# Re-timing of the SP engine's DMA issue order in the FFN phase: input tile prefetches and output stores against the routing-weight loads

A Trainium2 kernel in raw Bass, reviewed for correctness before it was run.

## The reference

~~~python
import numpy as np
import jax
import jax.numpy as jnp
def _softmax(x, axis=-1):
    return jax.nn.softmax(x, axis=axis)
def _gelu(x):
    return jax.nn.gelu(x, approximate=True)
def _silu(x):
    return jax.nn.silu(x)
def _sigmoid(x):
    return jax.nn.sigmoid(x)
def _layernorm(x, axis=-1, eps=1e-05):
    m = jnp.mean(x, axis=axis, keepdims=True)
    v = jnp.var(x, axis=axis, keepdims=True)
    return (x - m) / jnp.sqrt(v + eps)
def _scatter_add(tgt, idx, src, axis=0):
    return tgt.at[idx].add(src)
def _segment_sum(src, seg, n):
    return jax.ops.segment_sum(src, seg, n)
kernel_name = 'mk_vit_tower_d1_tok_img768_r4_ec43dc'
def setup_inputs(seed: int=0):
    np.random.seed(seed)
    _w = jnp.asarray
    def _rec_inputs():
        import jax
        import jax.numpy as jnp
        _rk = jax.random.key(seed)
        x = -0.000147625 + 0.999875 * jax.random.normal(jax.random.fold_in(_rk, 1), (128, 12, 224, 224), jnp.float32)
        return x
    x = _rec_inputs()
    def _L0_tok_setup():
        import jax, jax.numpy as jnp
        import numpy as np
        IMG = 224
        PATCH = 16
        EMBED = 192
        C = 12
        B = 64
        key = jax.random.key(seed)
        k1, k2 = jax.random.split(key)
        x = jax.random.normal(k1, (B, C, IMG, IMG), dtype=jnp.float32)
        channel_weights = jax.random.normal(k2, (C, EMBED), dtype=jnp.float32)
        return {'x': x, 'channel_weights': channel_weights}
    _L0_tok_all = _L0_tok_setup()
    _L0_tok_in = {k: v for k, v in _L0_tok_all.items() if k in ('channel_weights',)}
    del _L0_tok_all
    def _L0_attn_setup():
        import jax, jax.numpy as jnp
        import numpy as np
        B, N, C = (64, 80, 192)
        NUM_HEADS = 12
        LENS_Z = 64
        SCALE = (C // NUM_HEADS) ** (-0.5)
        key = jax.random.key(seed)
        k1, k2, k3 = jax.random.split(key, 3)
        x = jax.random.normal(k1, (B, N, C), dtype=jnp.float32)
        proj_w = jax.random.normal(k2, (C, C), dtype=jnp.float32) * 0.02
        proj_b = jax.random.normal(k3, (C,), dtype=jnp.float32) * 0.02
        return {'x': x, 'proj_w': proj_w, 'proj_b': proj_b}
    _L0_attn_all = _L0_attn_setup()
    _L0_attn_in = {k: v for k, v in _L0_attn_all.items() if k in ('proj_w', 'proj_b')}
    del _L0_attn_all
    def _L0_ffn_setup():
        import jax, jax.numpy as jnp
        import numpy as np
        from jax import lax
        DIM = 192
        INTER = 128
        E = 8
        G = 4
        TOPK_G = 2
        TOPK = 2
        ROUTE_SCALE = 1.0
        def _gate(x2, gate_weight, gate_bias):
            T = x2.shape[0]
            scores = jax.nn.sigmoid(x2 @ gate_weight.T)
            s = scores + gate_bias
            sv = s.reshape(T, G, E // G)
            top2, _ = lax.top_k(sv, 2)
            group_scores = top2.sum(-1)
            _, gidx = lax.top_k(group_scores, TOPK_G)
            gmask = jnp.zeros((T, G), bool).at[jnp.arange(T)[:, None], gidx].set(True)
            masked = jnp.where(gmask[:, :, None], sv, -jnp.inf).reshape(T, E)
            _, idx = lax.top_k(masked, TOPK)
            w = jnp.take_along_axis(scores, idx, axis=1)
            w = w / (w.sum(-1, keepdims=True) + 1e-06) * ROUTE_SCALE
            return (w, idx)
        key = jax.random.key(seed)
        ks = jax.random.split(key, 9)
        s = 1.0 / np.sqrt(DIM)
        si = 1.0 / np.sqrt(INTER)
        return {'x': jax.random.normal(ks[0], (4, 1024, DIM), jnp.float32), 'gate_weight': jax.random.uniform(ks[1], (E, DIM), jnp.float32, -s, s), 'gate_bias': jnp.zeros((E,), jnp.float32), 'w1': jax.random.uniform(ks[2], (E, INTER, DIM), jnp.float32, -s, s), 'w2': jax.random.uniform(ks[3], (E, DIM, INTER), jnp.float32, -si, si), 'w3': jax.random.uniform(ks[4], (E, INTER, DIM), jnp.float32, -s, s), 'sw1': jax.random.uniform(ks[5], (INTER, DIM), jnp.float32, -s, s), 'sw2': jax.random.uniform(ks[6], (DIM, INTER), jnp.float32, -si, si), 'sw3': jax.random.uniform(ks[7], (INTER, DIM), jnp.float32, -s, s)}
    _L0_ffn_all = _L0_ffn_setup()
    _L0_ffn_in = {k: v for k, v in _L0_ffn_all.items() if k in ('gate_weight', 'gate_bias', 'w1', 'w2', 'w3', 'sw1', 'sw2', 'sw3')}
    del _L0_ffn_all
    return {'x': x, 'L0_tok_channel_weights': _L0_tok_in['channel_weights'], 'L0_attn_proj_w': _L0_attn_in['proj_w'], 'L0_attn_proj_b': _L0_attn_in['proj_b'], 'L0_ffn_gate_weight': _L0_ffn_in['gate_weight'], 'L0_ffn_gate_bias': _L0_ffn_in['gate_bias'], 'L0_ffn_w1': _L0_ffn_in['w1'], 'L0_ffn_w2': _L0_ffn_in['w2'], 'L0_ffn_w3': _L0_ffn_in['w3'], 'L0_ffn_sw1': _L0_ffn_in['sw1'], 'L0_ffn_sw2': _L0_ffn_in['sw2'], 'L0_ffn_sw3': _L0_ffn_in['sw3']}
def reference(x, L0_tok_channel_weights, L0_attn_proj_w, L0_attn_proj_b, L0_ffn_gate_weight, L0_ffn_gate_bias, L0_ffn_w1, L0_ffn_w2, L0_ffn_w3, L0_ffn_sw1, L0_ffn_sw2, L0_ffn_sw3):
    import jax
    import jax.numpy as jnp
    def _L0_tok_ref(x, channel_weights):
        import jax, jax.numpy as jnp
        import numpy as np
        IMG = 224
        PATCH = 16
        EMBED = 192
        C = 12
        B = 64
        Bb, Cc, H, W = x.shape
        K = PATCH
        n = H // K
        pooled = x.reshape(Bb, Cc, n, K, n, K).sum(axis=(3, 5))
        out = jnp.einsum('bcij,ce->bije', pooled, channel_weights)
        return out.reshape(Bb, n * n, EMBED)
    def _L0_attn_ref(x, proj_w, proj_b):
        import jax, jax.numpy as jnp
        import numpy as np
        B, N, C = (64, 80, 192)
        NUM_HEADS = 12
        LENS_Z = 64
        SCALE = (C // NUM_HEADS) ** (-0.5)
        q = x[:, :LENS_Z]
        k = x[:, LENS_Z:]
        v = k
        attn = jnp.einsum('bqc,bkc->bqk', q, k) * SCALE
        attn = jax.nn.softmax(attn, axis=-1)
        out = jnp.einsum('bqk,bkc->bqc', attn, v)
        out = jnp.transpose(out, (0, 2, 1)).reshape(out.shape[0], -1, C)
        out = out @ proj_w.T + proj_b
        return jnp.concatenate([out, k], axis=1)
    def _L0_ffn_ref(x, gate_weight, gate_bias, w1, w2, w3, sw1, sw2, sw3):
        import jax, jax.numpy as jnp
        import numpy as np
        from jax import lax
        DIM = 192
        INTER = 128
        E = 8
        G = 4
        TOPK_G = 2
        TOPK = 2
        ROUTE_SCALE = 1.0
        def _gate(x2, gate_weight, gate_bias):
            T = x2.shape[0]
            scores = jax.nn.sigmoid(x2 @ gate_weight.T)
            s = scores + gate_bias
            sv = s.reshape(T, G, E // G)
            top2, _ = lax.top_k(sv, 2)
            group_scores = top2.sum(-1)
            _, gidx = lax.top_k(group_scores, TOPK_G)
            gmask = jnp.zeros((T, G), bool).at[jnp.arange(T)[:, None], gidx].set(True)
            masked = jnp.where(gmask[:, :, None], sv, -jnp.inf).reshape(T, E)
            _, idx = lax.top_k(masked, TOPK)
            w = jnp.take_along_axis(scores, idx, axis=1)
            w = w / (w.sum(-1, keepdims=True) + 1e-06) * ROUTE_SCALE
            return (w, idx)
        B, S, D = x.shape
        x2 = x.reshape(-1, D)
        T = x2.shape[0]
        weights, indices = _gate(x2, gate_weight, gate_bias)
        cw = jnp.zeros((T, E), x.dtype).at[jnp.arange(T)[:, None], indices].add(weights)
        h1 = jnp.einsum('td,eid->tei', x2, w1)
        h3 = jnp.einsum('td,eid->tei', x2, w3)
        h = jax.nn.silu(h1) * h3
        y = jnp.einsum('tei,edi,te->td', h, w2, cw)
        z = jax.nn.silu(x2 @ sw1.T) * (x2 @ sw3.T) @ sw2.T
        return (y + z).reshape(B, S, D)
    h = _L0_tok_ref(x, L0_tok_channel_weights)
    h = h + _L0_attn_ref(_layernorm(h, axis=-1), L0_attn_proj_w, L0_attn_proj_b)
    h = h + _L0_ffn_ref(_layernorm(h, axis=-1), L0_ffn_gate_weight, L0_ffn_gate_bias, L0_ffn_w1, L0_ffn_w2, L0_ffn_w3, L0_ffn_sw1, L0_ffn_sw2, L0_ffn_sw3)
    return h
_drawn_inputs = setup_inputs
def setup_inputs(seed=0):
    import zlib
    import numpy as np
    out = dict(_drawn_inputs(seed))
    spreads = {'L0_ffn_gate_bias': (0.0, 0.8)}
    factors = {'L0_attn_proj_w': 8.0,
     'L0_attn_proj_b': 46.313,
     'L0_ffn_gate_weight': 8.0,
     'L0_ffn_w1': 8.0,
     'L0_ffn_w2': 8.0,
     'L0_ffn_w3': 8.0,
     'L0_ffn_sw1': 8.0,
     'L0_ffn_sw2': 8.0,
     'L0_ffn_sw3': 8.0}
    for name, (base, spread) in spreads.items():
        noise = np.random.default_rng([zlib.crc32(name.encode()), seed]).standard_normal(out[name].shape)
        drawn = base * np.exp(spread * noise) if base else spread * noise
        out[name] = jnp.asarray(drawn.astype(out[name].dtype))
    for name, factor in factors.items():
        out[name] = (out[name] * factor).astype(out[name].dtype)
    return out
~~~

## The kernel before

This version passed the check below.

Parts that the change does not touch are left out, as marked.

~~~python
import concourse.bass as bass
from concourse import mybir
from concourse.alu_op_type import AluOpType as ALU
from contextlib import ExitStack
F32 = mybir.dt.float32
BF16 = mybir.dt.bfloat16
F32R = mybir.dt.float32r
ACT = mybir.ActivationFunctionType
AX = mybir.AxisListType
NB, CH, IMG, PATCH = 128, 12, 224, 16
NP = IMG // PATCH
TOK, NQ, D = NP * NP, 64, 192
NK = TOK - NQ
NE, INTER = 8, 128
EX = NE + 1
EPS = 1e-5
GB = 16
NG = NB // GB
CG = 3
HALF = NP // 2
HT = HALF * NP
UNITS = 2 * GB
UC, XC = CH + 2, CH
SPL = 3
ROW = IMG * PATCH
TILES = CG * HALF
SLOTS = 2
CHUNKS = [(True, 0, 512), (True, 512, 512), (False, 0, 512), (False, 2048, 64)]
CHUNKS += [(False, 512 * i, 512) for i in (1, 2, 3)]
TT = [(n + 127) // 128 for _, _, n in CHUNKS]
QCH = 2
EVAC = [sum((t + 1) // 2 for t in TT[QCH:c + 1]) for c in range(len(TT))]
KPAD = 2176
NCH = len(CHUNKS)
STEPS = NCH * EX
GT = 8 + 17
CWCOL = 1024 + GB * NK
SHARE = {"dve": [(0, 5), (5, 9)], "act": [(9, 12), (12, NP)], "pool": None}
SHARE0 = {"dve": [(0, 8)], "act": [(8, 12)], "pool": (12, NP)}
POOL_MAX = 2
ROWS = 3
PLAN = {
    2: [("fin", 0)],
    3: [("tok", 0), ("V", 0)],
    4: [("stats", 0), ("pow", 0)],
    5: [("pow", 1)],
    6: [("stats2", 0), ("pow", 2)],
    7: [("pow", 3), ("PHT", 0), ("VHw", 0), ("Uw", 0)],
    8: [("PHT", 1), ("VHT", 0), ("Uw", 1)],
    9: [("S", 0), ("S", 1), ("Uw", 2)],
    11: [("S", 2), ("VHw", 1)],
    12: [("ET", 0), ("VHT", 1)],
    13: [("ET", 1), ("U", 0)],
    14: [("AH", 0), ("S", 3), ("S", 4)],
    16: [("S", 5), ("U", 1)],
    18: [("U", 2)],
    19: [("ET", 2), ("M", 0)],
    20: [("ET", 3), ("M", 1)],
    21: [("AH", 1), ("U", 3), ("U", 4)],
    22: [("U", 5), ("U", 6)],
    23: [("U", 7), ("M", 2)],
    24: [("M", 3), ("Xw", 0)],
    25: [("H", 0), ("Xw", 1)],
    26: [("H", 1), ("Xw", 2)],
    27: [("H", 2)],
    28: [("H", 3), ("H", 4)],
    29: [("H", 5)],
    30: [("H", 6), ("H", 7)],
    31: [("x2", 0), ("X", 0)],
    32: [("X", 1), ("X", 2)],
    33: [("x2", 1), ("X", 3)],
    34: [("x2", 2), ("X", 4)],
    35: [("X", 5)],
    36: [("XT", 0), ("XT", 1)],
    37: [("x2", 3), ("X", 6)],
    38: [("x2", 4), ("X", 7)],
    39: [("XT", 2)],
    40: [("XT", 3)],
    41: [("GQ", 0)],
    42: [("GQ", 1), ("keyG", 0)],
    43: [("keyG", 1), ("G", 0)],
    57: [("C", 0), ("C", 1)],
    58: [("C", 2), ("C", 6)],
    59: [("C", 3), ("C", 4), ("C", 5)],
}
A_FIRST = 2
GATES = 36
for _s in range(12):
    PLAN[45 + _s] = [("gate", n) for n in range(3 * _s, min(GATES, 3 * _s + 3))] + PLAN.get(45 + _s, [])
ITEMS = [it for s in sorted(PLAN) for it in PLAN[s]]
PE_KINDS = ("tok", "V", "PHT", "VHT", "S", "U", "ET", "AH", "M", "X", "H", "XT", "GQ", "G", "C")
DVE_KINDS = ("tok", "H", "AH", "XT")
ROUNDS = [it for it in ITEMS if it[0] in PE_KINDS]
NR = len(ROUNDS)
R = {it: i for i, it in enumerate(ROUNDS)}
BYDVE = [sum(1 for it in ROUNDS[:i + 1] if it[0] in DVE_KINDS) for i in range(NR)]
BYACT = [i + 1 - BYDVE[i] for i in range(NR)]
S_IMGS = [(0, 3), (3, 3), (6, 2), (8, 3), (11, 3), (14, 2)]
LINKS = 57
CW_RING = 7
CW_AHEAD = 5
CW_USES = NCH * NE
assert CW_USES % CW_RING == 0
LATE = {s: i for i, s in enumerate([4, 6, 8, 10, 12, 13, 16, 19, 22, 25, 29, 36, 38, 41, 46, 49, 52, 55, 58])}
EARLY = {0: 19, 1: 20}
POOL_TILES = TILES + len(LATE)
LATE0 = {s: i for i, s in enumerate([4, 6, 8, 10, 12, 14, 16, 18, 20, 22, 25, 28, 31, 34, 38, 44, 47, 50, 53])}
def items_at(step):
    return PLAN.get(step, [])
def share(g, t):
    return SHARE0 if pool_sums(g, t) else SHARE
def pool_sums(g, t):
    return g.k is None and g.off * TILES + t < POOL_TILES
def tiles_at(g, step, groups_left=2):
    found = []
    if groups_left >= 1 and step in EARLY:
        found.append((g.plus(1), EARLY[step]))
    late = LATE0 if g.off < 0 else LATE
    if groups_left >= 2 and step in late:
        found.append((g.plus(2), late[step]))
    return found
class G:
    def __init__(self, k, off):
        self.k, self.off = k, off
    def plus(self, n):
        return G(self.k, self.off + n)
    @property
    def par(self):
        return self.off % 2
    def num(self):
        return self.off if self.k is None else self.k * 2 + self.off
    def at(self, per_group, n):
        v = self.off * per_group + n
        return v if self.k is None else self.k * (2 * per_group) + v
    def slot(self, t):
        return (self.off * TILES + t) % SLOTS
    def landed(self, t):
        v = 16 * ((self.off * TILES + t) // SLOTS + 1)
        return v if self.k is None else self.k * (16 * 2 * TILES // SLOTS) + v
    def bank(self, r):
        return (self.off * NR + r) % 2
    def stored(self, c):
        def upto(g, c):
            n = 0
            for gg in range(g + 1):
                for cc in range(NCH if gg < g else c + 1):
                    if (gg + cc) % 2 == (g + c) % 2:
                        n += TT[cc]
            return n
        n = upto(self.off, c) * 16
        return n if self.k is None else self.k * (sum(TT) * 16) + n
    def before(self, c):
        return self.stored(c) - 16 * TT[c]
def wait(eng, sem, value):
    if not isinstance(value, int) or value > 0:
        eng.wait_ge(sem, value)
def build(nc, x, cw, proj_w, proj_b, gate_w, gate_b, w1, w2, w3, sw1, sw2, sw3, out):
    ctx = ExitStack()
    with ctx:
        def sb(name, shape, dt=F32):
            return ctx.enter_context(nc.sbuf_tensor(name, shape, dt))
        def sem(name):
            return ctx.enter_context(nc.semaphore(name))
# ... lines 164 to 189 left out
        HR = 3
        ffn = sb("ffn", [128, HR + 2 + CW_RING, 512])
        stage = sb("stage", [128, 2, 4, D])
        Ptok = sb("Ptok", [HT, UNITS, CH])
        V = sb("V", [HT, UNITS, CH + 1])
# ... lines 195 to 197 left out
        SPT = sb("SPT", [HT, UNITS, SPL, SPL, UC], BF16)
        PH = sb("PH", [HT, UNITS, 32])
        PHT = sb("PHT", [128, 2, 4, HT])
        VHT = sb("VHT", [128, 8, NQ])
# ... lines 202 to 210 left out
        silu = [ffn[:, HR + i, :] for i in range(2)]
        cwb = [ffn[:, HR + 2 + i, :] for i in range(CW_RING)]
        cw_rows = nc.dram_tensor("cw_rows", (2, NE, CWCOL), F32).ap()
        VHpad = attw[0:NQ, 0:1024].rearrange("p (b n) -> p b n", b=8)
        E = attw[0:NQ, 1024:1024 + 8 * TOK].rearrange("p (b n) -> p b n", b=8)
        ET = attw[0:HT, 1024 + 8 * TOK:].rearrange("p (u q) -> p u q", u=16)
# ... lines 217 to 227 left out
        WSP = tokT[0:CH, :, :].rearrange("p a b -> p (a b)")[:, 0:SPL * (2 * EX * INTER + NE)].rearrange(
            "p (s n) -> p s n", s=SPL)
        CSP = SPT[0:UC, :, :, :, :].rearrange("p a b c d -> p (a b c d)")[:, 0:SPL * D].rearrange("p (s n) -> p s n", s=SPL)
# ... lines 231 to 242 left out
        bank = [ctx.enter_context(nc.psum_tensor(f"bank{i}", [128, 512], F32)) for i in range(8)]
# ... lines 244 to 251 left out
        cw_out = [sem("cw_out_first"), sem("cw_out_rest")]
        cw_landed = [sem(f"cw_landed{i}") for i in range(CW_RING)]
        l2_step, evac_dve, evac_act = sem("l2_step"), sem("evac_dve"), sem("evac_act")
        out_stored = [sem(f"out_stored{i}") for i in range(2)]
# ... lines 256 to 272 left out
        PREP = [("CWcT", 0), ("CWcT", 1), ("G", 0), ("gate", 0), ("repG", 0), ("gate", 1)]
        PREP += [("W0", i) for i in range(5)] + [("W1", i) for i in range(5)]
        PREP += [("Wc", i) for i in range(5)] + [("w2", i) for i in range(5)] + [("proj", 0), ("proj", 1)]
        WCOLS = 2 * EX * INTER
        def tiles_after(r):
            return [t for t in range(TILES) if min(len(PREP) - 1, 3 + t * 4 // 3) == r]
        P_AT = {it: i for i, it in enumerate(PREP)}
        P_DVE = [kind in ("W0", "W1", "gate") or i % 2 == 0 for i, (kind, _) in enumerate(PREP)]
        P_DVE_N = [sum(P_DVE[:i + 1]) for i in range(len(PREP))]
        P_ACT_N = [i + 1 - P_DVE_N[i] for i in range(len(PREP))]
# ... lines 283 to 311 left out
        def _(sp):
            sp.dma_start(CWn, cw).then_inc(cw_in, 16)
            sp.wait_ge(const_done, 1)
            sp.dma_start(CW14[CH + 1:UC, :], proj_b.rearrange("(a d) -> a d", a=1)).then_inc(pb_in, 16)
            for k, (w, shared) in enumerate(((w1, sw1), (w3, sw3))):
                sp.dma_start(w13_nat[:, k * EX:k * EX + NE, :], w.rearrange("e i d -> i e d")).then_inc(w_in, 16)
                sp.dma_start(w13_nat[:, k * EX + NE, :], shared).then_inc(w_in, 16)
# ... lines 319 to 335 left out
            def load(g, t):
                for s in (dve_summed, act_summed):
                    wait(sp, s, g.at(TILES, t - SLOTS + 1))
                if pool_sums(g, t - SLOTS):
                    wait(sp, pool_read, g.at(TILES, t - SLOTS + 1))
                slot = g.slot(t)
                sp.dma_start(xt[:, slot, :], x_rows(g.num(), t)).then_inc(x_in[slot], 16)
# ... lines 343 to 347 left out
                    sp.wait_ge(evac_dve, g.at(4, 2 * c + 2))
                else:
                    sp.wait_ge(evac_act, g.at(EVAC[-1], EVAC[c]))
                og = out.rearrange("(g b) t d -> g b t d", b=GB)[g.num()]
                for t in range((n + 127) // 128):
                    if query:
                        b0 = (col + 128 * t) // NQ
                        dst = og[b0:b0 + 2, 0:NQ, :]
                    elif n == 512:
                        dst = og[4 * t:4 * t + 4, NQ + col // GB:NQ + col // GB + 32, :]
                    else:
                        dst = og[:, TOK - 4:TOK, :]
                    sp.dma_start(dst, st[0:min(n, 128), t, :]).then_inc(done, 16)
            def load_after(g, t):
                if t + SLOTS < TILES:
                    load(g, t + SLOTS)
                elif g.k is not None or g.off < NG - 1:
                    load(g.plus(1), t + SLOTS - TILES)
            def cw_rows_out(g, step):
                for kind, i in items_at(step):
                    if kind == "C":
                        n = 512 if i < 6 else 64
                        sp.wait_ge(aux_act, g.at(BYACT[-1], BYACT[R[("C", i)]]))
                        sp.dma_start(cw_rows[g.par, :, 512 * i:512 * i + n], cw_stage[i][:, 0:n])\
                          .then_inc(cw_out[1 if i else 0], 16)
            def cw_load(g, step):
                c, e = divmod(step, EX)
                if e == NE:
                    return
                query, col, n = CHUNKS[c]
                use = c * NE + e
                slot = use % CW_RING
                def slot_free(use):
                    back = use - CW_RING
                    wait(sp, h_done, g.at(STEPS, back // NE * EX + back % NE + 1))
                if use == 0:
                    sp.wait_ge(cw_out[0], g.at(16, 16))
                elif use == NE:
                    sp.wait_ge(cw_out[1], g.at(96, 96))
                else:
                    slot_free(use + 1 if use + 1 in (NE, CW_USES) else use)
                at = col if query else 1024 + col
                sp.dma_start(cwb[slot][:, 0:n], cw_rows[g.par, e, at:at + n].partition_broadcast(128))\
                  .then_inc(cw_landed[slot], 16)
            def cw_ahead(g, step, left):
                if left:
                    cw_rows_out(g.plus(1), step)
                if step + CW_AHEAD < STEPS:
                    if g.off >= 0:
                        cw_load(g, step + CW_AHEAD)
                elif left:
                    cw_load(g.plus(1), step + CW_AHEAD - STEPS)
            def ffn_dma(g, left):
                for step in range(STEPS):
                    c, e = divmod(step, EX)
                    for gt_, t in tiles_at(g, step, left):
                        load_after(gt_, t)
                    cw_ahead(g, step, left)
                    if e == 3 and c > 0:
                        store(g, c - 1)
                store(g, NCH - 1)
            for t in range(TILES):
                load_after(G(None, 0), t)
            for step in range(A_FIRST, STEPS):
                for gt_, t in tiles_at(G(None, -1), step):
                    load_after(gt_, t)
                cw_ahead(G(None, -1), step, 1)
            ffn_dma(G(None, 0), 2)
            with sp.Fori(0, 2) as k:
                for off in (1, 2):
                    ffn_dma(G(k, off), 2)
            ffn_dma(G(None, 5), 2)
            ffn_dma(G(None, 6), 1)
            ffn_dma(G(None, 7), 0)
            for s in range(2):
                sp.wait_ge(out_stored[s], sum(TT) * 16 * NG // 2)
        @block.gpsimd
        def _(pool):
            links = [0]
            def link(ins):
                links[0] += 1
                ins.then_inc(pool_link, 1)
                pool.wait_ge(pool_link, links[0])
            nc.gpsimd.memset(CW14[:, :], 1.0).then_inc(const_done, 1)
            link(nc.gpsimd.memset(ident[:, :], 0.0))
            link(nc.gpsimd.affine_select(out=ident[:, :], in_=ident[:, :], compare_op=ALU.not_equal, fill=1.0,
                                         base=0, pattern=[[-1, 128]], channel_multiplier=1))
            nc.gpsimd.tensor_copy(identb[:, :], ident[:, :]).then_inc(const_done, 1)
            nc.gpsimd.memset(mhalf[:, :], -0.5)
            link(nc.gpsimd.memset(rep, 0.0))
            link(nc.gpsimd.affine_select(out=rep.rearrange("p (b c s) -> p b c s", b=GB, c=CH),
                                         in_=rep.rearrange("p (b c s) -> p b c s", b=GB, c=CH),
                                         compare_op=ALU.not_equal, fill=1.0, base=0,
                                         pattern=[[0, GB], [-1, CH], [0, 2]], channel_multiplier=1))
            link(nc.gpsimd.memset(bmask, 0.0))
            for c in range(CH):
                link(nc.gpsimd.affine_select(out=bmask.rearrange("p k (s b) -> p k s b", s=2),
                                             in_=bmask.rearrange("p k (s b) -> p k s b", s=2),
                                             compare_op=ALU.not_equal, fill=1.0, base=-2 * c,
                                             pattern=[[128, CG], [-1, 2], [-2 * CH, GB]], channel_multiplier=1))
            link(nc.gpsimd.memset(rmask, 1.0))
            link(nc.gpsimd.affine_select(out=rmask, in_=rmask, compare_op=ALU.is_ge, fill=0.0, base=0,
                                         pattern=[[-CH, 8]], channel_multiplier=1))
            link(nc.gpsimd.affine_select(out=rmask, in_=rmask, compare_op=ALU.is_ge, fill=0.0, base=CH - 1,
                                         pattern=[[CH, 8]], channel_multiplier=-1))
            for i in range(NE):
                nc.gpsimd.memset(order8[:, i:i + 1], float(NE - i))
            nc.gpsimd.memset(Wx[:, :], 0.0)
            link(nc.gpsimd.memset(keymask[:, :], 1.0))
            link(nc.gpsimd.memset(keymask[0:NQ, 0:GB], 0.0))
            nc.gpsimd.memset(PH[:, :, :], 0.0).then_inc(const_done, 1)
            def pool_tile(g, t, a, b):
                n = (b - a) * PATCH
                src = xt[:, g.slot(t), :].rearrange("p (h w) -> p h w", h=PATCH)[:, :, a * PATCH:b * PATCH]
                kh = kh_sum[:, :, 0:n]
                def add(step, out, in0, in1):
                    nc.gpsimd.tensor_tensor(out=out, in0=in0, in1=in1, op=ALU.add).then_inc(tree_step, 1)
                    pool.wait_ge(tree_step, g.at(2 * TILES, 2 * t + step))
                pool.wait_ge(x_in[g.slot(t)], g.landed(t))
                wait(pool, pool_summed, g.at(TILES, t))
                nc.gpsimd.tensor_tensor(out=kh, in0=src[:, 0:8, :], in1=src[:, 8:16, :],
                                        op=ALU.add).then_inc(pool_read, 1)
                pool.wait_ge(pool_read, g.at(TILES, t + 1))
                add(1, kh[:, 0:4, :], kh[:, 0:4, :], kh[:, 4:8, :])
                add(2, kh[:, 0:2, :], kh[:, 0:2, :], kh[:, 2:4, :])
                wait(pool, rows_used, g.at(TILES, t - ROWS + 1))
                nc.gpsimd.tensor_tensor(out=row_sum[:, t % ROWS, 0:n], in0=kh[:, 0, :], in1=kh[:, 1, :],
                                        op=ALU.add).then_inc(pool_summed, 1)
            def item(g, kind, i):
                if kind == "pow":
# ... lines 478 to 481 left out
                    nc.gpsimd.tensor_tensor(out=stat[:, 3 * a + 1, u], in0=stat[:, 3 * a, u], in1=mhalf[0:HT, u],
                                            op=ALU.pow).then_inc(rstd_ready, 1)
                elif kind == "x2" and i == 0:
                    pool.wait_ge(var_ready, g.at(3, 3))
                    nc.gpsimd.tensor_tensor(out=rq[:, 1, :], in0=rq[:, 0, :], in1=mhalf[:, 0:8],
                                            op=ALU.pow).then_inc(rstd_ready, 1)
            def step_pool(g, step, left):
                for gt_, t in tiles_at(g, step, left):
                    if pool_sums(gt_, t):
                        pool_tile(gt_, t, *share(gt_, t)["pool"])
                if left:
                    for kind, i in items_at(step):
                        item(g.plus(1), kind, i)
            def scale(g, step):
# ... lines 496 to 499 left out
                use = c * NE + e
                slot = use % CW_RING
                pool.wait_ge(cw_landed[slot], g.at(16 * CW_USES // CW_RING, 16 * (use // CW_RING + 1)))
                pool.wait_ge(silu_done, g.at(STEPS, step + 1))
                nc.gpsimd.tensor_tensor(out=cwb[slot][:, 0:n], in0=silu[(g.par + step) % 2][:, 0:n],
                                        in1=cwb[slot][:, 0:n], op=ALU.mult).then_inc(scaled, 1)
            def ffn_pool(g, left):
                for step in range(STEPS):
                    scale(g, step)
                    step_pool(g, step, left)
            for t in range(TILES):
                pool_tile(G(None, 0), t, *share(G(None, 0), t)["pool"])
            pool.wait_ge(ready, 1)
            for step in range(A_FIRST, STEPS):
                step_pool(G(None, -1), step, 2)
            ffn_pool(G(None, 0), 2)
# ... lines 516 to 522 left out
        def _(act):
# ... lines 524 to 534 left out
            def act_tile(g, t, a, b, last_part=True):
# ... lines 536 to 543 left out
                if last_part:
                    last.then_inc(act_summed, 1)
            for r in range(len(PREP)):
                if not P_DVE[r]:
                    prep(r)
# ... lines 549 to 557 left out
            def item(g, kind, i):
                if kind not in PE_KINDS or kind in DVE_KINDS and kind != "XT":
                    return
                r = R[(kind, i)]
# ... lines 562 to 609 left out
            def evacuate(g, c):
                n = CHUNKS[c][2]
                act.wait_ge(l2_step, g.at(STEPS, (c + 1) * EX))
                wait(act, out_stored[(g.par + c) % 2], g.before(c))
                st = stage[:, (g.par + c) % 2, :, :].rearrange("p t d -> p (t d)")
# ... lines 615 to 617 left out
                else:
                    nc.scalar.copy(st[0:n, 0:D], out_ps[0][0:n, 0:D]).then_inc(evac_act, 1)
            def step_act(g, step, left):
                for back in (1, 0):
                    for gt_, t in tiles_at(g, step - back, left):
                        parts = share(gt_, t)["act"]
                        if back < len(parts):
                            act_tile(gt_, t, *parts[back], back == len(parts) - 1)
                if left:
                    for kind, i in items_at(step):
                        item(g.plus(1), kind, i)
            def ffn_act(g, left):
                for step in range(STEPS):
                    c, e = divmod(step, EX)
                    n = CHUNKS[c][2]
                    act.wait_ge(h1_ready, g.at(STEPS, step + 1))
                    wait(act, h_done, g.at(STEPS, step - 1))
                    p = (g.par + step) % 2
                    nc.scalar.activation(silu[p][:, 0:n], h_ps(g, step, 0)[:, 0:n], ACT.Silu).then_inc(silu_done, 1)
                    if e == 1 and c > 2:
                        evacuate(g, c - 1)
                    step_act(g, step, left)
                evacuate(g, NCH - 1)
            act.wait_ge(ready, 1)
            for step in range(A_FIRST, STEPS):
                step_act(G(None, -1), step, 2)
            ffn_act(G(None, 0), 2)
# ... lines 645 to 651 left out
        def _(dve):
# ... lines 653 to 669 left out
            def finish_rows(g, t, lo, hi):
                dve.wait_ge(pool_summed, g.at(TILES, t + 1))
                at = (t % HALF) * NP
                v.tensor_reduce(out=pooled[:, t // HALF, at + lo:at + hi],
                                in_=row_sum[:, t % ROWS, 0:(hi - lo) * PATCH].rearrange("p (j w) -> p j w", w=PATCH),
                                axis=AX.X, op=ALU.add).then_inc(rows_used, 1)
            def dve_sums(g, t, part=0):
                parts = share(g, t)["dve"]
                dve_tile(g, t, *parts[part], part == len(parts) - 1)
                if part == 0 and t > 0 and pool_sums(g, t - 1):
                    finish_rows(g, t - 1, *share(g, t - 1)["pool"])
            plink(v.memset(CWr[8 * CH:128, :, :, :], 0.0))
# ... lines 682 to 729 left out
            def spread_cwc():
# ... lines 731 to 736 left out
                plink(v.memset(SPT[0:NQ, 0:GB, 0, 0, CH + 1:UC], 1.0))
            for r in range(len(PREP)):
                if P_DVE[r]:
                    prep(r)
                for t in tiles_after(r):
                    dve_sums(G(None, 0), t)
                if r == 4:
                    spread_cwc()
            dve.wait_ge(prep_full, len(PREP))
            dve.wait_ge(wx_in, 9 * 16)
            plink(v.memset(VHpad, 0.0))
# ... lines 748 to 767 left out
            def item(g, kind, i):
# ... lines 769 to 772 left out
                if kind == "fin":
                    if pool_sums(g, TILES - 1):
                        finish_rows(g, TILES - 1, *share(g, TILES - 1)["pool"])
                elif kind == "tok":
                    v.tensor_copy(Ptok[:, :, :].rearrange("p (s b) c -> p s b c", s=2),
                                  ps[0:HT, 0:CG * 128].rearrange("p (b c s) -> p s b c", b=GB, c=CH)).then_inc(aux_dve, 1)
                elif kind == "stats":
# ... lines 780 to 783 left out
                    link(g, v.tensor_reduce(out=stat[:, 2, :], in_=val[:, :, 0:CH], axis=AX.X, op=ALU.add))
                    link(g, v.tensor_scalar(stat[:, 2, :], stat[:, 2, :], 1.0 / D, 0.0, ALU.mult, ALU.max))
                    v.tensor_scalar(stat[:, 0, :], stat[:, 2, :], EPS, None, ALU.add).then_inc(var_ready, 1)
                elif kind == "stats2":
# ... lines 788 to 797 left out
                elif kind == "VHw":
# ... lines 799 to 806 left out
                    ins.then_inc(vh_ready, 1)
                elif kind == "Uw" and i == 0:
                    wait(dve, aux_full, g.at(NR, R[("X", 7)] + 1 - NR))
                    link(g, v.tensor_tensor(out=val[:, :, 0:CH], in0=Ptok[:, :, :],
                                            in1=stat[:, 5, :].unsqueeze(2).to_broadcast([HT, UNITS, CH]), op=ALU.mult))
                    link(g, v.tensor_copy(val[:, :, CH:CH + 1], V[:, :, CH:CH + 1]))
                elif kind == "Uw":
                    split3(g, i, val[:, :, :], CH + 1, u_rep)
                elif kind == "Xw" and i == 0:
                    dve.wait_ge(rstd_ready, g.at(5, 4))
                    link(g, v.tensor_tensor(out=stat[:, 7, :], in0=stat[:, 4, :], in1=stat[:, 5, :], op=ALU.mult))
# ... lines 818 to 823 left out
                elif kind == "S_max":
# ... lines 825 to 827 left out
                    v.tensor_reduce(out=sums[:, 0, b0:b0 + nb],
                                    in_=aux[g.bank(r)][0:NQ, 0:nb * NK].rearrange("p (b k) -> p b k", b=nb),
                                    axis=AX.X, op=ALU.max, negate=True).then_inc(max_ready, 1)
                elif kind == "AH":
                    link(g, v.reciprocal(sums[:, 2, 8 * i:8 * i + 8], sums[:, 1, 8 * i:8 * i + 8]))
# ... lines 833 to 836 left out
                elif kind == "H":
                    v.bn_stats(bst[:, i, 0:6], ps[:, 0:D])
                    v.tensor_copy(h2q[:, i, :], ps[:, 0:D]).then_inc(aux_dve, 1)
                elif kind == "x2" and i == 0:
                    dve.wait_ge(aux_dve, g.at(BYDVE[-1], BYDVE[R[("H", 7)]]))
                    dve.sem_inc(dve_passed, 1)
# ... lines 843 to 862 left out
            def gates(g, n):
# ... lines 864 to 885 left out
                elif n == 4:
                    ins = v.tensor_reduce(out=best, in_=ga, axis=AX.X, op=ALU.max)
                elif n == 5:
                    ins = v.tensor_tensor(out=gc, in0=ga, in1=over(best, 4), op=ALU.is_equal)
                elif n == 6:
                    ins = v.tensor_tensor(out=gc, in0=gc, in1=order(4), op=ALU.mult)
                elif n == 7:
                    ins = v.tensor_reduce(out=best, in_=gc, axis=AX.X, op=ALU.max)
                elif n == 8:
                    ins = v.tensor_tensor(out=gb_, in0=gc, in1=over(best, 4), op=ALU.is_equal)
                elif n == 9:
                    ins = v.scalar_tensor_tensor(out=ga, in0=gb_, scalar=-1e30, in1=ga, op0=ALU.mult, op1=ALU.add)
                elif n == 10:
                    ins = v.tensor_reduce(out=best, in_=ga, axis=AX.X, op=ALU.max)
                elif n == 11:
                    ins = v.tensor_tensor(out=ga, in0=ga, in1=over(best, 4), op=ALU.is_equal)
                elif n == 12:
                    ins = v.tensor_tensor(out=ga, in0=ga, in1=order(4), op=ALU.mult)
                elif n == 13:
                    ins = v.tensor_reduce(out=best, in_=ga, axis=AX.X, op=ALU.max)
                elif n == 14:
                    ins = v.tensor_tensor(out=gc, in0=ga, in1=over(best, 4), op=ALU.is_equal)
# ... lines 908 to 915 left out
                elif n == 19:
                    ins = v.tensor_reduce(out=best, in_=b, axis=AX.X, op=ALU.max)
                elif n == 20:
                    ins = v.tensor_tensor(out=c, in0=b, in1=over(best, NE), op=ALU.is_equal)
                elif n == 21:
                    ins = v.tensor_tensor(out=c, in0=c, in1=order(NE), op=ALU.mult)
                elif n == 22:
                    ins = v.tensor_reduce(out=best, in_=c, axis=AX.X, op=ALU.max)
                elif n == 23:
                    ins = v.tensor_tensor(out=d, in0=c, in1=over(best, NE), op=ALU.is_equal)
                elif n == 24:
                    ins = v.scalar_tensor_tensor(out=b, in0=d, scalar=-2e30, in1=b, op0=ALU.mult, op1=ALU.add)
                elif n == 25:
                    ins = v.tensor_reduce(out=best, in_=b, axis=AX.X, op=ALU.max)
                elif n == 26:
                    ins = v.tensor_tensor(out=c, in0=b, in1=over(best, NE), op=ALU.is_equal)
                elif n == 27:
                    ins = v.tensor_tensor(out=c, in0=c, in1=order(NE), op=ALU.mult)
                elif n == 28:
                    ins = v.tensor_reduce(out=best, in_=c, axis=AX.X, op=ALU.max)
                elif n == 29:
                    ins = v.tensor_tensor(out=b, in0=c, in1=over(best, NE), op=ALU.is_equal)
# ... lines 938 to 949 left out
                if n == GATES - 1:
                    ins.then_inc(gates_done, 1)
                    assert links[0] == LINKS, links[0]
                else:
                    links[0] += 1
                    ins.then_inc(dve_link, 1)
            def step_dve(g, step, left):
                if left:
                    for kind, i in items_at(step):
                        item(g.plus(1), "S_max" if kind == "S" else kind, i)
                for back in (1, 0):
                    for gt_, t in tiles_at(g, step - back, left):
                        if back < len(share(gt_, t)["dve"]):
                            dve_sums(gt_, t, back)
            def evacuate(g, c):
                dve.wait_ge(l2_step, g.at(STEPS, (c + 1) * EX))
                wait(dve, out_stored[(g.par + c) % 2], g.before(c))
                for b in range(2):
                    v.tensor_tensor(out=stage[:, (g.par + c) % 2, 2 * b:2 * b + 2, :],
                                    in0=out_ps[b][:, 0:2 * D].rearrange("p (t d) -> p t d", t=2),
                                    in1=h2q[:, 4 * c + 2 * b:4 * c + 2 * b + 2, :], op=ALU.add).then_inc(evac_dve, 1)
            def ffn_dve(g, left):
                for step in range(STEPS):
                    c, e = divmod(step, EX)
                    n = CHUNKS[c][2]
                    if e == 1 and c in (1, 2):
                        evacuate(g, c - 1)
                    p = (g.par + step) % 2
                    if e == NE:
                        dve.wait_ge(silu_done, g.at(STEPS, step + 1))
                    else:
                        dve.wait_ge(scaled, g.at(CW_USES, c * NE + e + 1))
                    dve.wait_ge(h3_ready, g.at(STEPS, step + 1))
                    wait(dve, l2_step, g.at(STEPS, step - HR + 1))
                    v.tensor_tensor(out=h[step % HR][:, 0:n], in0=h_ps(g, step, 1)[:, 0:n],
                                    in1=(silu[p] if e == NE else cwb[(c * NE + e) % CW_RING])[:, 0:n],
                                    op=ALU.mult).then_inc(h_done, 1)
                    step_dve(g, step, left)
            for step in range(A_FIRST, STEPS):
                step_dve(G(None, -1), step, 2)
            ffn_dve(G(None, 0), 2)
# ... lines 991 to 997 left out
        def _(pe):
            mm = nc.tensor.matmul
            pe.wait_ge(const_done, 2)
            for r, (kind, i) in enumerate(PREP):
                ps = aux[r % 2]
                if r >= 2:
# ... lines 1004 to 1058 left out
            pe.wait_ge(ready, 1)
            def products(o, left, right):
                for q in range(len(left)):
                    ins = mm(o, left[q], right[q], start=(q == 0), stop=(q == len(left) - 1))
                return ins
            def item(g, kind, i):
# ... lines 1065 to 1078 left out
                if kind in source:
                    src = R[source[kind]]
                    if kind == "H":
                        src = max(src, R[("U", 7)])
                    if ROUNDS[src][0] in DVE_KINDS:
                        dve_rounds = max(dve_rounds or 0, BYDVE[src])
                    else:
                        act_rounds = max(act_rounds or 0, BYACT[src])
                if act_rounds is not None:
                    wait(pe, aux_act, g.at(BYACT[-1], act_rounds))
                if dve_rounds is not None:
                    wait(pe, aux_dve, g.at(BYDVE[-1], dve_rounds))
                if kind == "tok":
                    for s in (dve_summed, act_summed):
                        pe.wait_ge(s, g.at(TILES, TILES))
                    if pool_sums(g, 0):
                        pe.wait_ge(rows_used, min(POOL_TILES, g.at(TILES, TILES)))
                    for k in range(CG):
                        last = nc.tensor.transpose(ps[0:HT, 128 * k:128 * k + 128], pooled[:, k, :], ident[:, :])
# ... lines 1098 to 1187 left out
            def layer2(g, step):
                c, e = divmod(step, EX)
                query, col, n = CHUNKS[c]
                if e == 0:
# ... lines 1192 to 1195 left out
                    else:
                        pe.wait_ge(evac_act, g.at(EVAC[-1], EVAC[c - 1]))
                pe.wait_ge(h_done, g.at(STEPS, step + 1))
                m = min(n, 128)
                for t in range((n + 127) // 128):
                    o = out_ps[t // 2][0:m, D * (t % 2):D * (t % 2) + D]
                    if e == 0 and not query:
                        mm(o, UTk[g.par][:, col + 128 * t:col + 128 * t + m], CWx[:, :], start=(t % 2 == 0), stop=False,
                           skip_group_check=True)
                    last = mm(o, h[step % HR][:, 128 * t:128 * t + m], W2T[:, e, :],
                              start=(e == 0 and query and t % 2 == 0), stop=(e == NE), skip_group_check=True)
                last.then_inc(l2_step, 1)
            def ffn_pe(g, left):
                for step in range(STEPS):
                    c, e = divmod(step, EX)
                    query, col, n = CHUNKS[c]
                    wait(pe, h_done, g.at(STEPS, step - 1))
                    if step == 0:
                        pe.wait_ge(aux_act, g.at(BYACT[-1], BYACT[-1]))
                    for k, o in ((0, h_ps(g, step, 0)), (1, h_ps(g, step, 1))):
                        if k == 1 and step >= 2:
                            layer2(g, step - 2)
                        w = (k * EX + e) * INTER
# ... lines 1219 to 1224 left out
                        last.then_inc(h1_ready if k == 0 else h3_ready, 1)
                    if left:
                        for kind, i in items_at(step):
                            item(g.plus(1), kind, i)
                layer2(g, STEPS - 2)
                layer2(g, STEPS - 1)
            for kind, i in ITEMS:
                item(G(None, 0), kind, i)
# ... lines 1233 to 1239 left out
INS = ["x", "L0_tok_channel_weights", "L0_attn_proj_w", "L0_attn_proj_b", "L0_ffn_gate_weight", "L0_ffn_gate_bias",
       "L0_ffn_w1", "L0_ffn_w2", "L0_ffn_w3", "L0_ffn_sw1", "L0_ffn_sw2", "L0_ffn_sw3"]
def kernel(**inputs):
# ... lines 1243 to 1247 left out
    for name in INS:
        a = np.ascontiguousarray(inputs[name])
        arrays[f"in_{name}"] = a
        args.append(nc.dram_tensor(f"in_{name}", a.shape, mybir.dt.from_np(a.dtype), kind="ExternalInput").ap())
    out = nc.dram_tensor("out_0", (NB, TOK, D), F32, kind="ExternalOutput").ap()
# ... lines 1253 to 1256 left out
~~~

## The change

SP issues every DMA in program order, so a prefetch that waits for a tile still being summed holds up the routing-weight loads (`cw_load`) behind it. The change places each input-tile prefetch `LOAD_BEHIND = 3` steps after the step that sums the tile whose slot it reuses, so that its wait is normally already met. It also moves each chunk's output store, except the last chunk's, from `e == 5 - 2` to `e == 5`, so that the evacuation it waits for is well past. The tile schedule on the compute engines stays as it was, and an assert keeps every delayed prefetch inside its own group.

~~~diff
--- before.py
+++ after.py
@@ -96,15 +96,16 @@
 BYDVE = [sum(1 for it in ROUNDS[:i + 1] if it[0] in DVE_KINDS) for i in range(NR)]
 BYACT = [i + 1 - BYDVE[i] for i in range(NR)]
 S_IMGS = [(0, 3), (3, 3), (6, 2), (8, 3), (11, 3), (14, 2)]
 LINKS = 57
+LATE = {s: i for i, s in enumerate([4, 6, 8, 10, 12, 13, 16, 19, 22, 25, 29, 36, 38, 41, 46, 49, 52, 55, 58])}
+EARLY = {0: 19, 1: 20}
+POOL_TILES = TILES + len(LATE)
+LOAD_BEHIND = 3
 CW_RING = 7
 CW_AHEAD = 5
 CW_USES = NCH * NE
-assert CW_USES % CW_RING == 0
-LATE = {s: i for i, s in enumerate([4, 6, 8, 10, 12, 13, 16, 19, 22, 25, 29, 36, 38, 41, 46, 49, 52, 55, 58])}
-EARLY = {0: 19, 1: 20}
-POOL_TILES = TILES + len(LATE)
+assert CW_USES % CW_RING == 0 and max(LATE) + LOAD_BEHIND < STEPS
 LATE0 = {s: i for i, s in enumerate([4, 6, 8, 10, 12, 14, 16, 18, 20, 22, 25, 28, 31, 34, 38, 44, 47, 50, 53])}
 def items_at(step):
     return PLAN.get(step, [])
 def share(g, t):
@@ -399,18 +400,18 @@
                     cw_load(g.plus(1), step + CW_AHEAD - STEPS)
             def ffn_dma(g, left):
                 for step in range(STEPS):
                     c, e = divmod(step, EX)
-                    for gt_, t in tiles_at(g, step, left):
+                    for gt_, t in tiles_at(g, step - LOAD_BEHIND, left):
                         load_after(gt_, t)
                     cw_ahead(g, step, left)
-                    if e == 3 and c > 0:
+                    if e == 5 and c > 0:
                         store(g, c - 1)
                 store(g, NCH - 1)
             for t in range(TILES):
                 load_after(G(None, 0), t)
             for step in range(A_FIRST, STEPS):
-                for gt_, t in tiles_at(G(None, -1), step):
+                for gt_, t in tiles_at(G(None, -1), step - LOAD_BEHIND) if step - LOAD_BEHIND >= A_FIRST else []:
                     load_after(gt_, t)
                 cw_ahead(G(None, -1), step, 1)
             ffn_dma(G(None, 0), 2)
             with sp.Fori(0, 2) as k:
~~~

## The check

The check is the build for the chip, then a run in the instruction-level simulator with its race detector on. The run must end, and the outputs must be finite and agree with the reference within bounds. The ways it can end:

A. it passes
B. a data race: two accesses to the same memory (SBUF, PSUM or DRAM) that nothing orders, a PSUM bank conflict among them
C. a semaphore race: a wait that different increments can meet, or an increment or clear that is not ordered with a wait and can change what the wait sees
D. deadlock or hang: instructions wait on each other for ever, whether the build finds the cycle, the simulator stops, or the run times out
E. NaN or inf turns up in an output or on the way
F. wrong values: finite, but they differ from the reference by more than the check allows
G. a read of memory that was never written or still holds another tile's data, or an access out of bounds
H. the build refuses the kernel: no space, an operand or instruction that the hardware rules do not allow, or a check of the builder such as low-precision accumulation
I. the chip stops the program with an error

## The review, before the run

Only SP's program order changes. No wait value, increment, address or compute instruction differs. The risks are a prefetch that is lost or doubled, a wait cycle through in-order SP, and an ordering that some other access took from SP's old order.

**Set of loads.** `LATE` keys run from 4 to 58 and `EARLY` keys are 0 and 1. The delayed positions are 3, 4, 7, 9, 11, 13, 15, 16, 19, …, 55, 58, 61, all below `STEPS` = 63. A negative `step - LOAD_BEHIND` matches no key. Each `ffn_dma` call, inside the `Fori` or outside it, therefore issues the same loads in the same relative order. In the prelude, the guard `step - LOAD_BEHIND >= A_FIRST` keeps out the `EARLY` keys that the old range also skipped. `LATE0` ends at 53, so its last load moves to 56, still before the C rows at 57. SP's prelude sequence is therefore unchanged.

**xt slots.** `load` still waits for `dve_summed`, `act_summed` and, where Pool takes a share, `pool_read` of the tile that held the slot. Each slot keeps its own `x_in` semaphore. The next increment on it is issued only after every reader has passed `landed(t)`.

**Deadlock, tiles.** Tile i+2 is loaded at SP step LATE[i]+3 and consumed at LATE[i+2]. The tightest case is tile 3 at step 10: tile 5 is loaded at SP step 13 and needed at engine step 13. That load waits for tile 3, finished in steps 10 and 11. The nearest earlier wait is `cw_load` of step 16 at SP step 11: use 15, back 8, step 9, so `h_done >= 10`. Nothing there needs engine step 13.

Tile 0 of the next group is loaded at SP step 3 and needed at step 4. Before it, use 7 at SP step 2 waits for `h_done >= 2`, and DVE's step 1 needs only tile 19, loaded at SP step 58 of the previous group.

At the end, tile 18 is loaded at SP step 55, ahead of the C waits at 57 to 59. Tiles 19 and 20 are loaded at 58 and 61 for steps 0 and 1 of the next group. Use 55 at SP step 56 waits for `h_done >= 56`, which is step 55, before tile 18 is used at 58.

**Deadlock, stores.** `store(g, c - 1)` now sits at 9c+5, and its evacuation runs at 9c+1. Evacuation of chunk c, at step 9(c+1)+1 or, for the last chunk, after the loop, needs the store of c−2 at SP step 9(c−1)+5. Parity carries over groups because `NCH` is odd. The last two chunks are stored at step 59 and after the loop, ahead of the next group's evacuations.

**Ordering lost by cw_load.** These loads no longer follow the wait for the current tile sums. They do not need it. `slot_free` waits for the `h_done` of the slot's last use, and DVE reached that through `scaled`, so Pool's in-place write is covered too. Uses 8 and 0 skip `slot_free`, but uses 7 and 55 wait on their behalf: `h_done >= 2` and `>= 56`. Some `cw_load`s now precede a store's evacuation wait. PE and the evacuators wait on `evac_*` and `out_stored` themselves.

**Ordering carried by x_in.** A load at L followed a store when L > 9c+3. Now it does when L+3 > 9c+5, which is L > 9c+2. No load moves ahead of a store, so each landing implies at least what it did before.

**cw_rows and cw_stage.** `cw_rows_out` keeps its `aux_act` wait, and uses 0 and 8 keep their `cw_out` waits. Parity reuse of `cw_rows` is covered by the `h_done` waits of the group between.

**Build and numerics.** `LATE` and `LOAD_BEHIND` are defined before the assert: 56 % 7 is 0 and 61 < 63. The conditional expression in the `for` header is valid Python. No arithmetic changes, and each load fills the same slot.

The place that deserves the least trust is the tile 3 to tile 5 interval, where SP and the consumers meet at step 13. The count above closes it.

Chances: A 94%, B 2%, C 1%, D 2%, E 0%, F 0.5%, G 0%, H 0.5%, I 0%.

Forecast: A

## The result

The version passed the check. It also gave the right result on a Trainium2 chip.

## An earlier try

An earlier version of this change failed with a data race:

~~~text
RaceCondition: Single-core race (core 0)
WRITE(xt) without proper synchronization with prior op WRITE(xt) that updates x_in1 to 176, but this WRITE only waited on x_in1 >= 160. Both are SDMA packets (numbered per (queue, engine) ring, over the whole run, in the order their producers registered them): prior is packets on HWDGE queue of SP (qSPDynamicHW) engines 0,1,2,3,4,5,6,7,8,9,10,11,12,13,14,15 (#52 on engine 0); current is packets on HWDGE queue of SP (qSPDynamicHW) engines 0,1,2,3,4,5,6,7,8,9,10,11,12,13,14,15 (#54 on engine 0): same ring (engine 0), but no packet from #52 up to (not including) #54 carries DMB or WB, and a bit o [cut]
Prior Instruction I-167 :  SP DMACopy wait:S[pool_read]>=20 out=[dt.float32@xt_set+3584:[[7168, 128], [1, 3584]]] in=[dt.float32@in_x_set+9633792:[[25088, 128], [1, 3584]]] queue=qSPDynamicHW mode=Copy oob_is_err=True cce_op=AluOpType.bypass single_packet=False ant_dge_precooked=True  update:S[x_in1]+=16
[cut]
~~~

From that version to this one:

~~~diff
--- before.py
+++ after.py
@@ -404,19 +404,19 @@
                     for gt_, t in tiles_at(g, step - LOAD_BEHIND, left):
                         load_after(gt_, t)
                     cw_ahead(g, step, left)
                     if e == 5 and c > 0:
                         store(g, c - 1)
                 store(g, NCH - 1)
             for t in range(TILES):
                 load_after(G(None, 0), t)
             for step in range(A_FIRST, STEPS):
-                for gt_, t in tiles_at(G(None, -1), step - LOAD_BEHIND):
+                for gt_, t in tiles_at(G(None, -1), step - LOAD_BEHIND) if step - LOAD_BEHIND >= A_FIRST else []:
                     load_after(gt_, t)
                 cw_ahead(G(None, -1), step, 1)
             ffn_dma(G(None, 0), 2)
             with sp.Fori(0, 2) as k:
                 for off in (1, 2):
                     ffn_dma(G(k, off), 2)
             ffn_dma(G(None, 5), 2)
             ffn_dma(G(None, 6), 1)
             ffn_dma(G(None, 7), 0)
~~~

## Which parts matter

Each of these was run through the same check:

- the change without its part at lines 103 to 106 (from `assert CW_USES % CW_RING == 0`) of the kernel before: passed the check
- the change without its part at lines 403 to 406 (from `for gt_, t in tiles_at(g, step, left):`) of the kernel before: passed the check

## Why

Only the order in which SP issues its DMAs can differ. Three things had to hold: the same set of loads, no wait cycle, and no loss of an ordering that another access needs.

**Each tile is loaded once.** In the groups, `tiles_at(g, step - LOAD_BEHIND, left)` runs over steps 0 to 62. The `EARLY` keys 0 and 1 land at SP steps 3 and 4, the last `LATE` key, 58, lands at 61, and negative arguments match nothing.

The prelude is the delicate place. `for t in range(TILES): load_after(G(None, 0), t)` already covers tiles 19 and 20 of group 0, which prefetch tiles 0 and 1 of group 1. The old loop began at `A_FIRST` = 2 and so never reached keys 0 and 1. Shifted by three without a guard, steps 3 and 4 reach them and issue both prefetches again.

The earlier try did exactly this, and its only difference from the passing version is the missing `if step - LOAD_BEHIND >= A_FIRST else []`. The race report fits the numbers:
- Group 1, tile 0 has slot 21 % 2 = 1 and `landed` = 16 * (21 // 2 + 1) = 176.
- Its wait is `pool_read` >= 21 - 1 = 20.
- Its source offset is 16 * 12 * 224 * 224 = 9633792, as printed.

The duplicate has the same waits. They prove only that tile 19 was read, after 160. Nothing in them waits for the first copy to land. Sharing a ring does not order the two writes, as the Trainium skill's page "DMA: Bandwidth & Descriptors" also says. Each extra load would also have pushed a slot's `x_in` count 16 ahead of every later `landed` value; that consequence was not run.

With the guard, the prelude loads move three steps but stay in order. The last `LATE0` key, 53, goes to 56, before the first C row at 57, and no other SP DMA is issued in between. SP's prelude sequence equals the old one.

**No wait cycle.** In code order, tile 5's load sits at SP step 13 and its consumers at engine step 13. The load waits for tile 3, which DVE and ACT sum at steps 10 and 11. The nearest wait ahead of it, use 15 at SP step 11, asks for `h_done` >= 10. Neither needs step 13. The assert keeps 58 + `LOAD_BEHIND` under 63: a value of 5 would drop the last prefetch of a group, and its consumers would wait for ever (not run).

**Stores.** `store(g, c - 1)` at 9c+5 still follows the evacuation at 9c+1. It precedes the next evacuation that reuses the same `stage` half, at 9(c+2)+1 or, for the last chunk, after the loop. No input-tile load moves ahead of a store. Some `cw_load`s and `cw_rows_out` DMAs do, and they keep their own waits on `h_done`, `cw_out` and `aux_act`.

**The runs with a part left out.** Leaving out the assert part passed; it emits no instruction, so that says nothing about ordering. Leaving out the `ffn_dma` part passed too. What then remains is the guarded prelude, whose order matches the old one, so that run shows the prelude edit harmless.

The new order inside the groups rests on the pass of the full version and the count above. How much larger `LOAD_BEHIND` could be, and whether the shift saves time, is not shown.

## On a chip

The version also gave the right result on a Trainium2 chip, so correctness is confirmed there for the run reported. Whether the shifted prefetches and stores reduce SP's stalls is not shown by either run. This rests on the stated result; no timing is shown.

## The review in hindsight

The forecast was right. The deciding step was the first one, where the review listed the delayed positions and then checked the prelude: "the guard `step - LOAD_BEHIND >= A_FIRST` keeps out the `EARLY` keys that the old range also skipped." The earlier try lacked exactly that guard and failed with a data race on `xt`.

The review also noted that "SP's prelude sequence is therefore unchanged", which explains why the run without the `ffn_dma` part passed.

One thing to add, which is no error in the review: it gave the place of least trust to the tile 3 to tile 5 interval, which its own count closes. The one failure shown, that of the earlier try, lay at the low end of the shifted range, in the prelude. The review did not say what would follow there without the guard: a second write to group 1's tiles 0 and 1 with no wait for the first to land, and counts on `x_in` that run ahead. The new assert covers only the high end, and the review did not remark on that.

## What to carry to other kernels

When a schedule lookup is shifted by a lag, check both ends of the loop: keys that fall off the top are lost, and keys that a starting bound used to skip can come into reach and, where other code already issues them, are issued twice. List the emitted set before and after the shift, because an assert on the maximum does not guard the minimum. A duplicated DMA carries the waits of the original and none on it, and being on the same ring does not order the two writes.
